# Four one-hot-picked tables instead of five, with the pick schedule retuned and the placement of picked vectors moved inside the round on ScalarE

A Trainium2 kernel in raw Bass, reviewed for correctness before it was run.

## The reference

~~~python
import numpy as np
import jax
import jax.numpy as jnp
def _softmax(x, axis=-1):
    return jax.nn.softmax(x, axis=axis)
def _gelu(x):
    return jax.nn.gelu(x, approximate=True)
def _silu(x):
    return jax.nn.silu(x)
def _sigmoid(x):
    return jax.nn.sigmoid(x)
def _layernorm(x, axis=-1, eps=1e-05):
    m = jnp.mean(x, axis=axis, keepdims=True)
    v = jnp.var(x, axis=axis, keepdims=True)
    return (x - m) / jnp.sqrt(v + eps)
def _scatter_add(tgt, idx, src, axis=0):
    return tgt.at[idx].add(src)
def _segment_sum(src, seg, n):
    return jax.ops.segment_sum(src, seg, n)
kernel_name = 'mk_dlrm_tower_d1_rec_r8_10e807'
def setup_inputs(seed: int=0):
    np.random.seed(seed)
    _w = jnp.asarray
    def _rec_inputs():
        import jax
        import jax.numpy as jnp
        _tk = jax.random.key(seed)
        ids = jnp.stack([jax.random.randint(jax.random.fold_in(_tk, 200 + f), (2048,), 0, v, jnp.int32) for f, v in enumerate([1000, 1250, 1250, 125000, 12500, 12500, 1250, 1000, 12500, 1250, 1250, 1250, 1250, 1250, 12500, 1000, 1000, 1250, 1250, 1250, 12500, 1000, 1250, 1250, 12500, 1000])], axis=1)
        tbl_0 = 0.05 * jax.random.normal(jax.random.fold_in(_tk, 500 + 0), (1000, 128), jnp.float32)
        tbl_1 = 0.05 * jax.random.normal(jax.random.fold_in(_tk, 500 + 1), (1250, 128), jnp.float32)
        tbl_2 = 0.05 * jax.random.normal(jax.random.fold_in(_tk, 500 + 2), (1250, 128), jnp.float32)
        tbl_3 = 0.05 * jax.random.normal(jax.random.fold_in(_tk, 500 + 3), (125000, 128), jnp.float32)
        tbl_4 = 0.05 * jax.random.normal(jax.random.fold_in(_tk, 500 + 4), (12500, 128), jnp.float32)
        tbl_5 = 0.05 * jax.random.normal(jax.random.fold_in(_tk, 500 + 5), (12500, 128), jnp.float32)
        tbl_6 = 0.05 * jax.random.normal(jax.random.fold_in(_tk, 500 + 6), (1250, 128), jnp.float32)
        tbl_7 = 0.05 * jax.random.normal(jax.random.fold_in(_tk, 500 + 7), (1000, 128), jnp.float32)
        tbl_8 = 0.05 * jax.random.normal(jax.random.fold_in(_tk, 500 + 8), (12500, 128), jnp.float32)
        tbl_9 = 0.05 * jax.random.normal(jax.random.fold_in(_tk, 500 + 9), (1250, 128), jnp.float32)
        tbl_10 = 0.05 * jax.random.normal(jax.random.fold_in(_tk, 500 + 10), (1250, 128), jnp.float32)
        tbl_11 = 0.05 * jax.random.normal(jax.random.fold_in(_tk, 500 + 11), (1250, 128), jnp.float32)
        tbl_12 = 0.05 * jax.random.normal(jax.random.fold_in(_tk, 500 + 12), (1250, 128), jnp.float32)
        tbl_13 = 0.05 * jax.random.normal(jax.random.fold_in(_tk, 500 + 13), (1250, 128), jnp.float32)
        tbl_14 = 0.05 * jax.random.normal(jax.random.fold_in(_tk, 500 + 14), (12500, 128), jnp.float32)
        tbl_15 = 0.05 * jax.random.normal(jax.random.fold_in(_tk, 500 + 15), (1000, 128), jnp.float32)
        tbl_16 = 0.05 * jax.random.normal(jax.random.fold_in(_tk, 500 + 16), (1000, 128), jnp.float32)
        tbl_17 = 0.05 * jax.random.normal(jax.random.fold_in(_tk, 500 + 17), (1250, 128), jnp.float32)
        tbl_18 = 0.05 * jax.random.normal(jax.random.fold_in(_tk, 500 + 18), (1250, 128), jnp.float32)
        tbl_19 = 0.05 * jax.random.normal(jax.random.fold_in(_tk, 500 + 19), (1250, 128), jnp.float32)
        tbl_20 = 0.05 * jax.random.normal(jax.random.fold_in(_tk, 500 + 20), (12500, 128), jnp.float32)
        tbl_21 = 0.05 * jax.random.normal(jax.random.fold_in(_tk, 500 + 21), (1000, 128), jnp.float32)
        tbl_22 = 0.05 * jax.random.normal(jax.random.fold_in(_tk, 500 + 22), (1250, 128), jnp.float32)
        tbl_23 = 0.05 * jax.random.normal(jax.random.fold_in(_tk, 500 + 23), (1250, 128), jnp.float32)
        tbl_24 = 0.05 * jax.random.normal(jax.random.fold_in(_tk, 500 + 24), (12500, 128), jnp.float32)
        tbl_25 = 0.05 * jax.random.normal(jax.random.fold_in(_tk, 500 + 25), (1000, 128), jnp.float32)
        _rk = jax.random.fold_in(_tk, 7)
        r_dense_features = -0.000520686 + 1.00062 * jax.random.normal(jax.random.fold_in(_rk, 101), (2048, 128), jnp.float32)
        W_top1 = 0.0405887 * jax.random.normal(jax.random.fold_in(_tk, 801), (607, 512), jnp.float32)
        W_top2 = 0.0441942 * jax.random.normal(jax.random.fold_in(_tk, 802), (512, 256), jnp.float32)
        W_top3 = 0.0625 * jax.random.normal(jax.random.fold_in(_tk, 803), (256, 1), jnp.float32)
        b_top1 = jnp.zeros((512,), jnp.float32)
        b_top2 = jnp.zeros((256,), jnp.float32)
        return (r_dense_features, ids, tbl_0, tbl_1, tbl_2, tbl_3, tbl_4, tbl_5, tbl_6, tbl_7, tbl_8, tbl_9, tbl_10, tbl_11, tbl_12, tbl_13, tbl_14, tbl_15, tbl_16, tbl_17, tbl_18, tbl_19, tbl_20, tbl_21, tbl_22, tbl_23, tbl_24, tbl_25, W_top1, b_top1, W_top2, b_top2, W_top3)
    r_dense_features, ids, tbl_0, tbl_1, tbl_2, tbl_3, tbl_4, tbl_5, tbl_6, tbl_7, tbl_8, tbl_9, tbl_10, tbl_11, tbl_12, tbl_13, tbl_14, tbl_15, tbl_16, tbl_17, tbl_18, tbl_19, tbl_20, tbl_21, tbl_22, tbl_23, tbl_24, tbl_25, W_top1, b_top1, W_top2, b_top2, W_top3 = _rec_inputs()
    def _L0_rec_setup():
        import jax, jax.numpy as jnp
        import numpy as np
        B, F, D = (2048, 26, 128)
        key = jax.random.key(seed)
        k1, k2 = jax.random.split(key)
        dense_features = jax.random.normal(k1, (B, D), dtype=jnp.float32)
        sparse_values = jax.random.normal(k2, (B, F, D), dtype=jnp.float32)
        return {'dense_features': dense_features, 'sparse_values': sparse_values}
    _L0_rec_all = _L0_rec_setup()
    _L0_rec_in = {k: v for k, v in _L0_rec_all.items() if k in ()}
    del _L0_rec_all
    return {'r_dense_features': r_dense_features, 'ids': ids, 'tbl_0': tbl_0, 'tbl_1': tbl_1, 'tbl_2': tbl_2, 'tbl_3': tbl_3, 'tbl_4': tbl_4, 'tbl_5': tbl_5, 'tbl_6': tbl_6, 'tbl_7': tbl_7, 'tbl_8': tbl_8, 'tbl_9': tbl_9, 'tbl_10': tbl_10, 'tbl_11': tbl_11, 'tbl_12': tbl_12, 'tbl_13': tbl_13, 'tbl_14': tbl_14, 'tbl_15': tbl_15, 'tbl_16': tbl_16, 'tbl_17': tbl_17, 'tbl_18': tbl_18, 'tbl_19': tbl_19, 'tbl_20': tbl_20, 'tbl_21': tbl_21, 'tbl_22': tbl_22, 'tbl_23': tbl_23, 'tbl_24': tbl_24, 'tbl_25': tbl_25, 'W_top1': W_top1, 'b_top1': b_top1, 'W_top2': W_top2, 'b_top2': b_top2, 'W_top3': W_top3}
def reference(r_dense_features, ids, tbl_0, tbl_1, tbl_2, tbl_3, tbl_4, tbl_5, tbl_6, tbl_7, tbl_8, tbl_9, tbl_10, tbl_11, tbl_12, tbl_13, tbl_14, tbl_15, tbl_16, tbl_17, tbl_18, tbl_19, tbl_20, tbl_21, tbl_22, tbl_23, tbl_24, tbl_25, W_top1, b_top1, W_top2, b_top2, W_top3):
    import jax
    import jax.numpy as jnp
    def _L0_rec_ref(dense_features, sparse_values):
        import jax, jax.numpy as jnp
        import numpy as np
        B, F, D = (2048, 26, 128)
        sd = jnp.einsum('bfd,bd->bf', sparse_values, dense_features)
        ss = jnp.einsum('bfd,bgd->bfg', sparse_values, sparse_values)
        iu, ju = jnp.triu_indices(F, k=1)
        pairs = ss[:, iu, ju]
        return jnp.concatenate([dense_features, sd, pairs], axis=1)
    e = jnp.stack([tbl_0[ids[:, 0]], tbl_1[ids[:, 1]], tbl_2[ids[:, 2]], tbl_3[ids[:, 3]], tbl_4[ids[:, 4]], tbl_5[ids[:, 5]], tbl_6[ids[:, 6]], tbl_7[ids[:, 7]], tbl_8[ids[:, 8]], tbl_9[ids[:, 9]], tbl_10[ids[:, 10]], tbl_11[ids[:, 11]], tbl_12[ids[:, 12]], tbl_13[ids[:, 13]], tbl_14[ids[:, 14]], tbl_15[ids[:, 15]], tbl_16[ids[:, 16]], tbl_17[ids[:, 17]], tbl_18[ids[:, 18]], tbl_19[ids[:, 19]], tbl_20[ids[:, 20]], tbl_21[ids[:, 21]], tbl_22[ids[:, 22]], tbl_23[ids[:, 23]], tbl_24[ids[:, 24]], tbl_25[ids[:, 25]]], axis=1)
    z = _L0_rec_ref(r_dense_features, e)
    z = z.reshape(z.shape[0], -1)
    h = jnp.concatenate([z, r_dense_features], axis=1)
    h = jnp.maximum(h @ W_top1 + b_top1, 0.0)
    h = jnp.maximum(h @ W_top2 + b_top2, 0.0)
    y = h @ W_top3
    return y
_drawn_inputs = setup_inputs
def setup_inputs(seed=0):
    import zlib
    import numpy as np
    out = dict(_drawn_inputs(seed))
    spreads = {'b_top1': (0.0, 0.1), 'b_top2': (0.0, 0.1)}
    factors = {}
    for name, (base, spread) in spreads.items():
        noise = np.random.default_rng([zlib.crc32(name.encode()), seed]).standard_normal(out[name].shape)
        drawn = base * np.exp(spread * noise) if base else spread * noise
        out[name] = jnp.asarray(drawn.astype(out[name].dtype))
    for name, factor in factors.items():
        out[name] = (out[name] * factor).astype(out[name].dtype)
    return out
~~~

## The kernel before

This version passed the check below.

~~~python
import concourse.bass as bass
from concourse import mybir
from contextlib import ExitStack
F32 = mybir.dt.float32
BF16 = mybir.dt.bfloat16
F16 = mybir.dt.float16
I32 = mybir.dt.int32
ACT = mybir.ActivationFunctionType
ALU = mybir.AluOpType
P = 128
TABLES = 26
VECS = TABLES + 1
SLOTS = 32
SHIFTS = (VECS - 1) // 2
PAIRS = VECS * SHIFTS
VECS_PER_CHUNK = 9
CHUNKS = VECS // VECS_PER_CHUNK
CHUNK = VECS_PER_CHUNK * SHIFTS
QUADS = P // 4
PER_FILL = 4
FILLS = QUADS // PER_FILL
PICKED = [0, 7, 15, 16, 21]
ROWS = 1000
PARTS = 8
ROWS_PER_PART = ROWS // PARTS
SPLIT = 3
GATHERED = [f for f in range(TABLES) if f not in PICKED]
DENSE = len(GATHERED)
ORDER = [*GATHERED, TABLES, *PICKED]
GROUP = 4
GROUPS = [list(range(g, min(g + GROUP, DENSE + 1))) for g in range(0, DENSE + 1, GROUP)]
NG = len(GROUPS)
NP = len(PICKED)
EARLY = 3
TURN_GAPS = (NG + 1) // 2
GAPS = TURN_GAPS + 4
GRAM_GAP, PAIRS_GAP, L1_GAP, L2_GAP = range(TURN_GAPS, GAPS)
PICKS = NP * PARTS * SPLIT
PICK_SHARES = [5] * (TURN_GAPS - 1) + [9, 25, 8, 4]
PICK_SHARES.append(PICKS // 2 - sum(PICK_SHARES))
PICK_AT = [sum((PICK_SHARES * 2)[:k]) for k in range(2 * GAPS + 1)]
def picks_complete(s, *gaps):
    per_table = PARTS * SPLIT
    return [k for g in gaps for k in range(NP)
            if PICK_AT[s * GAPS + g] < (k + 1) * per_table <= PICK_AT[s * GAPS + g + 1]]
SPLIT_ORDER = [(k, a) for k0 in range(0, NP, 2) for a in range(SPLIT) for k in range(k0, min(k0 + 2, NP))]
TAKEN_ORDER = [(k, a) for k, a in SPLIT_ORDER if a < SPLIT - 1]
def pair_rows():
    rows = []
    for v in range(VECS):
        for k in range(1, SHIFTS + 1):
            a, b = sorted((ORDER[v], ORDER[(v + k) % VECS]))
            if b == TABLES:
                rows.append(P + a)
            else:
                rows.append(P + TABLES + a * TABLES - a * (a + 1) // 2 + b - a - 1)
    return rows
def dlrm_tower(nc, dense, ids, picked_ids, tables, w1_pairs, w1_dense, b1, w2, b2, w3, eye, row_of, out):
    B = dense.shape[0]
    TILES = B // P
    ROUNDS = TILES // 2
    WIDE = 2 * P
    H1, H2 = w2.shape
    M1, M2 = H1 // P, H2 // P
    dense_v = dense.rearrange("(p t) d -> p t d", t=TILES)
    ids_v = ids.rearrange("(p t) f -> p t f", t=TILES)
    out_v = out.rearrange("b o -> o b")
    ctx = ExitStack()
    with ctx:
        def sb(name, shape, dt=F32):
            return ctx.enter_context(nc.sbuf_tensor(name, shape, dt))
        def pb(name, shape):
            return ctx.enter_context(nc.psum_tensor(name, shape, F32))
        def sem(name):
            return ctx.enter_context(nc.semaphore(name))
        ident = sb("ident", [P, P])
        rowid = sb("rowid", [ROWS_PER_PART, PARTS])
        w1p = sb("w1p", [CHUNK, CHUNKS, H1])
        w1d2 = sb("w1d2", [P, 2, H1])
        w1d = sb("w1d", [P, H1])
        w2s = sb("w2s", [P, M1, H2])
        w3s = sb("w3s", [P, M2])
        b1s = sb("b1s", [P, M1])
        b2s = sb("b2s", [P, M2])
        idx = [sb(f"idx{s}", [P, TABLES], I32) for s in range(2)]
        rows = [sb(f"rows{s}", [P, DENSE + 1, P]) for s in range(2)]
        vecs = [sb(f"vecs{s}", [P, P, SLOTS]) for s in range(2)]
        blocks = sb("blocks", [P, QUADS, VECS])
        dots = sb("dots", [P, VECS + SHIFTS, SLOTS])
        packed = sb("packed", [P, PAIRS])
        pairs = sb("pairs", [CHUNK, CHUNKS, P])
        h1 = sb("h1", [P, M1, P])
        h2 = sb("h2", [P, M2, P])
        y = sb("y", [1, P, TILES])
        idb = sb("idb", [ROWS_PER_PART, NP, WIDE], I32)
        idh = sb("idh", [ROWS_PER_PART, NP, WIDE], F16)
        onehot = [sb(f"onehot{k}", [ROWS_PER_PART, PARTS, WIDE], BF16) for k in range(NP)]
        parts = [sb(f"parts{k}", [ROWS_PER_PART, PARTS, SPLIT, P], BF16) for k in range(NP)]
        picks = sb("picks", [P, NP, WIDE])
        left = [onehot[k][:, :, :].bitcast(F32) for k in range(NP)]
        shifted = dots[:, :, :].rearrange("p a b -> p (a b)")
        shifted = bass.AP(tensor=shifted.tensor, offset=shifted.offset + SLOTS,
                          ap=[list(shifted.ap[0]), [SLOTS + 1, VECS], [SLOTS, SHIFTS]])
        turned = [pb(f"turned{b}", [P, GROUP, P]) for b in range(2)]
        gram = [pb(f"gram{b}", [P, 512]) for b in range(2)]
        picked = [pb(f"picked{b}", [P, 512]) for b in range(2)]
        small = pb("small", [P, 512])
        pre1 = pb("pre1", [P, M1, P])
        pairs_ps = small[0:CHUNK, 0:CHUNKS * P].rearrange("p (c s) -> p c s", c=CHUNKS)
        pre2 = small[:, 0:M2 * P].rearrange("p (m s) -> p m s", m=M2)
        y_ps = small[0:1, CHUNKS * P:(CHUNKS + 1) * P]
        eye_landed = sem("eye_landed")
        rowid_landed = sem("rowid_landed")
        weights_landed = sem("weights_landed")
        table_landed = [sem(f"table_landed{k}") for k in range(NP)]
        part_split = sem("part_split")
        part_taken = sem("part_taken")
        early_ids_landed = sem("early_ids_landed")
        late_ids_landed = sem("late_ids_landed")
        ids_cast = sem("ids_cast")
        onehot_ready = [sem(f"onehot_ready{k}") for k in range(NP)]
        picked_full = [sem(f"picked_full{b}") for b in range(2)]
        picked_kept = [sem(f"picked_kept{b}") for b in range(2)]
        placed = sem("placed")
        idx_landed = [sem(f"idx_landed{s}") for s in range(2)]
        dense_landed = [sem(f"dense_landed{s}") for s in range(2)]
        rows_landed = [[sem(f"rows_landed{s}_{g}") for g in range(NG)] for s in range(2)]
        rows_used = [sem(f"rows_used{s}") for s in range(2)]
        gathers_begun = sem("gathers_begun")
        w1d_summed = sem("w1d_summed")
        pads_zeroed = sem("pads_zeroed")
        turned_full = [sem(f"turned_full{b}") for b in range(2)]
        turned_kept = [sem(f"turned_kept{b}") for b in range(2)]
        gram_full = [sem(f"gram_full{b}") for b in range(2)]
        gram_kept = [sem(f"gram_kept{b}") for b in range(2)]
        dots_ready = sem("dots_ready")
        packed_ready = sem("packed_ready")
        pairs_full = sem("pairs_full")
        pairs_kept = sem("pairs_kept")
        pre1_full = sem("pre1_full")
        h1_ready = sem("h1_ready")
        pre2_full = sem("pre2_full")
        h2_ready = sem("h2_ready")
        y_full = sem("y_full")
        y_kept = sem("y_kept")
        stored = sem("stored")
        WEIGHT_DMAS = 6
        PICK_USES = [(NP + 1) // 2, NP // 2]
        LATE = NP - EARLY
        def load_picked_ids(eng, first, last, r, landed):
            src = picked_ids[first:last, r, :]
            src = bass.AP(tensor=src.tensor, offset=src.offset, ap=[[0, ROWS_PER_PART]] + [list(a) for a in src.ap])
            eng.dma_start(idb[:, first:last, :], src).then_inc(landed, 16)
        block = ctx.enter_context(nc.Block())
        @block.sync
        def _(sp):
            def load_tile(i, s):
                sp.wait_ge(rows_used[s], i + 1)
                sp.dma_start(idx[s][:, :], ids_v[:, i * 2 + s, :]).then_inc(idx_landed[s], 16)
                sp.dma_start(rows[s][:, DENSE, :], dense_v[:, i * 2 + s, :]).then_inc(dense_landed[s], 16)
            def load_table(k):
                src = tables[PICKED[k]].rearrange("(p c) d -> p c d", c=PARTS)
                sp.dma_start(left[k], src).then_inc(table_landed[k], 16)
            def round_(i, builds_early):
                sp.wait_ge(onehot_ready[NP - 1], i + 1)
                load_picked_ids(sp, EARLY, NP, i + 1, late_ids_landed)
                load_tile(i + 1, 0)
                load_tile(i + 1, 1)
                if builds_early:
                    sp.wait_ge(onehot_ready[EARLY - 1], i + 2)
                    load_picked_ids(sp, 0, EARLY, i + 2, early_ids_landed)
            load_table(0)
            load_tile(0, 0)
            for k in range(1, NP):
                load_table(k)
            sp.dma_start(rowid[:, :], row_of).then_inc(rowid_landed, 16)
            load_picked_ids(sp, 0, EARLY, 0, early_ids_landed)
            load_picked_ids(sp, EARLY, NP, 0, late_ids_landed)
            sp.dma_start(ident[:, :], eye).then_inc(eye_landed, 16)
            load_tile(0, 1)
            sp.dma_start(w1d2[:, :, :], w1_dense.rearrange("(a p) n -> p a n", a=2)).then_inc(weights_landed, 16)
            sp.dma_start(w1p[:, :, :], w1_pairs.rearrange("(c p) n -> p c n", c=CHUNKS)).then_inc(weights_landed, 16)
            sp.dma_start(w2s[:, :, :], w2.rearrange("(c p) n -> p c n", p=P)).then_inc(weights_landed, 16)
            with nc.allow_non_contiguous_dma(reason="a few hundred words, once"):
                sp.dma_start(b1s[:, :], b1.rearrange("(c p) -> p c", p=P)).then_inc(weights_landed, 16)
                sp.dma_start(b2s[:, :], b2.rearrange("(c p) -> p c", p=P)).then_inc(weights_landed, 16)
                sp.dma_start(w3s[:, :], w3.rearrange("(c p) o -> p (c o)", p=P)).then_inc(weights_landed, 16)
            sp.wait_ge(onehot_ready[EARLY - 1], 1)
            load_picked_ids(sp, 0, EARLY, 1, early_ids_landed)
            with sp.Fori(0, ROUNDS - 2) as i:
                round_(i, True)
            round_(ROUNDS - 2, False)
            sp.wait_ge(y_kept, 1 + TILES)
            sp.dma_start(out_v, y[:, :, :].rearrange("o p t -> o (p t)")).then_inc(stored, 16)
            sp.wait_ge(stored, 16)
        @block.gpsimd
        def _(pool):
            for free in (*rows_used, *turned_kept, *gram_kept, *picked_kept, dots_ready, y_kept):
                pool.sem_inc(free, 1)
            with pool.Fori(0, ROUNDS) as i:
                for s in range(2):
                    pool.wait_ge(idx_landed[s], (i + 1) * 16)
                    pool.sem_inc(gathers_begun, 1)
                    for g, group in enumerate(GROUPS):
                        for v in group:
                            if v != DENSE:
                                f = ORDER[v]
                                pool.indirect_dma_start(
                                    rows[s][:, v, :], None, tables[f],
                                    bass.IndirectOffsetOnAxis(ap=idx[s][:, f:f + 1], axis=0),
                                ).then_inc(rows_landed[s][g], 16)
        def keep_turned(eng, copy, i, s, bank):
            for g, group in enumerate(GROUPS):
                r = s * NG + g
                if r % 2 == bank:
                    eng.wait_ge(turned_full[bank], i * NG + (r // 2 + 1))
                    dst = vecs[s][:, :, group[0]:group[-1] + 1].rearrange("p (q j) v -> p v j q", j=4)
                    src = turned[bank][:, 0:len(group), :].rearrange("p v (j q) -> p v j q", j=4)
                    copy(dst, src).then_inc(turned_kept[bank], 1)
        def keep_gram(eng, copy, i, s, quadrants):
            for n in range(FILLS):
                eng.wait_ge(gram_full[n % 2], i * FILLS + (s * FILLS // 2 + n // 2 + 1))
                if n == 0:
                    eng.wait_ge(dots_ready, i * 2 + (1 + s))
                for j in quadrants:
                    src = gram[n % 2][32 * j:32 * j + 32, 0:PER_FILL * 4 * VECS]
                    src = src.rearrange("p (q j v) -> p q j v", j=4, v=VECS)[:, :, j, :]
                    last = copy(blocks[32 * j:32 * j + 32, n * PER_FILL:(n + 1) * PER_FILL, :], src)
                last.then_inc(gram_kept[n % 2], 1)
        @block.scalar
        def _(act):
            for k, a in SPLIT_ORDER:
                if a == 0:
                    act.wait_ge(table_landed[k], 16)
                else:
                    act.wait_ge(part_taken, TAKEN_ORDER.index((k, a - 1)) + 1)
                nc.scalar.copy(parts[k][:, :, a, :], left[k]).then_inc(part_split, 1)
            def keep_picked(k, n):
                b = k % 2
                act.wait_ge(picked_full[b], n * PICK_USES[b] + (k // 2 + 1))
                nc.scalar.copy(picks[:, k, :], picked[b][:, 0:WIDE]).then_inc(picked_kept[b], 1)
            def round_(i, picks_next):
                for b in range(2):
                    act.wait_ge(picked_kept[b], i * PICK_USES[b] + (1 + PICK_USES[b]))
                for s in range(2):
                    dst = vecs[s][:, :, DENSE + 1:VECS].rearrange("p (q j) v -> p v j q", j=4)
                    src = picks[:, :, s * P:(s + 1) * P].rearrange("p v (j q) -> p v j q", j=4)
                    nc.scalar.copy(dst, src).then_inc(placed, 1)
                for s in range(2):
                    keep_turned(act, nc.scalar.copy, i, s, 1)
                    if picks_next:
                        for k in picks_complete(s, *range(TURN_GAPS)):
                            keep_picked(k, i + 1)
                    keep_gram(act, nc.scalar.copy, i, s, (0, 1))
                    if picks_next:
                        for k in picks_complete(s, GRAM_GAP):
                            keep_picked(k, i + 1)
                    act.wait_ge(dots_ready, i * 2 + (1 + s + 1))
                    nc.scalar.copy(packed[:, :].rearrange("p (v k) -> p v k", k=SHIFTS),
                                   shifted).then_inc(packed_ready, 1)
                    act.wait_ge(pairs_full, i * 2 + (s + 1))
                    nc.scalar.copy(pairs[:, :, :], pairs_ps).then_inc(pairs_kept, 1)
                    act.wait_ge(pre1_full, i * 2 + (s + 1))
                    for m in range(M1):
                        nc.scalar.activation(h1[:, m, :], pre1[:, m, :], ACT.Relu,
                                             bias=b1s[:, m:m + 1]).then_inc(h1_ready, 1)
                    if picks_next:
                        for k in picks_complete(s, PAIRS_GAP, L1_GAP):
                            keep_picked(k, i + 1)
                    act.wait_ge(pre2_full, i * 2 + (s + 1))
                    for m in range(M2):
                        nc.scalar.activation(h2[:, m, :], pre2[:, m, :], ACT.Relu,
                                             bias=b2s[:, m:m + 1]).then_inc(h2_ready, 1)
                    if picks_next:
                        for k in picks_complete(s, L2_GAP):
                            keep_picked(k, i + 1)
                    act.wait_ge(y_full, i * 2 + (s + 1))
                    nc.scalar.copy(y[:, :, bass.ds(i * 2 + s, 1)],
                                   y_ps.rearrange("o (p t) -> o p t", t=1)).then_inc(y_kept, 1)
            for k in range(NP):
                keep_picked(k, 0)
            act.wait_ge(weights_landed, 16 * WEIGHT_DMAS)
            with act.Fori(0, ROUNDS - 1) as i:
                round_(i, True)
            round_(ROUNDS - 1, False)
        @block.vector
        def _(dve):
            for s in range(2):
                nc.vector.memset(vecs[s][:, :, VECS:SLOTS], 0.0).then_inc(pads_zeroed, 1)
            def take(k, a):
                dve.wait_ge(part_split, SPLIT_ORDER.index((k, a)) + 1)
                nc.vector.tensor_tensor(left[k], left[k], parts[k][:, :, a, :],
                                        ALU.subtract).then_inc(part_taken, 1)
            def build(k, n, landed, casts):
                dve.wait_ge(landed, n * 16 + 16)
                if isinstance(n, int) and n == 0:
                    dve.wait_ge(part_split, SPLIT_ORDER.index((k, SPLIT - 1)) + 1)
                else:
                    b = k % 2
                    dve.wait_ge(picked_full[b], (n - 1) * PICK_USES[b] + (k // 2 + 1))
                nc.vector.tensor_copy(idh[:, k, :], idb[:, k, :]).then_inc(ids_cast, 1)
                dve.wait_ge(ids_cast, casts + 1)
                for c in range(PARTS):
                    last = nc.vector.tensor_scalar(onehot[k][:, c, :], idh[:, k, :], rowid[:, c:c + 1], None,
                                                   ALU.is_equal)
                last.then_inc(onehot_ready[k], 1)
            def round_(i, picks_next, builds_early):
                for s in range(2):
                    keep_turned(dve, nc.vector.tensor_copy, i, s, 0)
                    keep_gram(dve, nc.vector.tensor_copy, i, s, (2, 3))
                    for b in range(2):
                        dve.wait_ge(gram_kept[b], i * (2 * FILLS) + (1 + (s + 1) * FILLS))
                    by_vec = blocks[:, :, :].rearrange("p q v -> p v q")
                    nc.vector.transpose(dots[:, 0:VECS, :], by_vec)
                    nc.vector.transpose(dots[:, VECS:VECS + SHIFTS, :], by_vec[:, 0:SHIFTS, :]).then_inc(dots_ready, 1)
                    if s == 0 and picks_next:
                        for k in range(EARLY, NP):
                            build(k, i + 1, late_ids_landed, i * NP + (NP + EARLY + k - EARLY))
                    if s == 1 and builds_early:
                        for k in range(EARLY):
                            build(k, i + 2, early_ids_landed, i * NP + (NP + EARLY + LATE + k))
            for at, (k, a) in enumerate(TAKEN_ORDER):
                take(k, a)
                if at == 0:
                    dve.wait_ge(rowid_landed, 16)
                if a == SPLIT - 2 and k % 2 and k > 1:
                    for done in (k - 3, k - 2):
                        build(done, 0, early_ids_landed if done < EARLY else late_ids_landed, done)
            for k in range((NP - 1) // 2 * 2 - (2 if NP % 2 else 0), NP):
                build(k, 0, early_ids_landed if k < EARLY else late_ids_landed, k)
            dve.wait_ge(weights_landed, 16 * WEIGHT_DMAS)
            nc.vector.tensor_tensor(w1d[:, :], w1d2[:, 0, :], w1d2[:, 1, :], ALU.add).then_inc(w1d_summed, 1)
            for k in range(EARLY):
                build(k, 1, early_ids_landed, NP + k)
            with dve.Fori(0, ROUNDS - 2) as i:
                round_(i, True, True)
            round_(ROUNDS - 2, True, False)
            round_(ROUNDS - 1, False, False)
        @block.tensor
        def _(pe):
            def pick(n, first, last):
                for at in range(first, last):
                    k, (c, a) = at // (PARTS * SPLIT), divmod(at % (PARTS * SPLIT), SPLIT)
                    b = k % 2
                    begins, ends = at % (PARTS * SPLIT) == 0, (at + 1) % (PARTS * SPLIT) == 0
                    if begins:
                        pe.wait_ge(onehot_ready[k], n + 1)
                        pe.wait_ge(picked_kept[b], n * PICK_USES[b] + (1 + k // 2))
                    product = nc.tensor.matmul(picked[b][:, 0:WIDE], parts[k][:, c, a, :], onehot[k][:, c, :],
                                               start=begins, stop=ends)
                    if ends:
                        product.then_inc(picked_full[b], 1)
            def round_(i, picks_next):
                for s in range(2):
                    def gap(g):
                        if picks_next:
                            pick(i + 1, PICK_AT[s * GAPS + g], PICK_AT[s * GAPS + g + 1])
                    for g, group in enumerate(GROUPS):
                        r = s * NG + g
                        n = sum(v != DENSE for v in group)
                        if n:
                            pe.wait_ge(rows_landed[s][g], i * (16 * n) + 16 * n)
                        if DENSE in group:
                            pe.wait_ge(dense_landed[s], i * 16 + 16)
                        pe.wait_ge(turned_kept[r % 2], i * NG + (1 + r // 2))
                        for k, v in enumerate(group):
                            last = nc.tensor.transpose(turned[r % 2][:, k, :], rows[s][:, v, :], ident[:, :])
                        last.then_inc(turned_full[r % 2], 1)
                        if g % 2 or g == NG - 1:
                            gap(g // 2)
                    for b in range(2):
                        used = len([r for r in range((s + 1) * NG) if r % 2 == b])
                        pe.wait_ge(turned_kept[b], i * NG + (1 + used))
                    pe.wait_ge(placed, i * 2 + (s + 1))
                    four = vecs[s][:, :, :].rearrange("p (q j) v -> p q j v", j=4)
                    for n in range(FILLS):
                        pe.wait_ge(gram_kept[n % 2], i * (2 * FILLS) + (1 + s * FILLS + n // 2 * 2))
                        for k in range(PER_FILL):
                            q = n * PER_FILL + k
                            last = nc.tensor.matmul(
                                gram[n % 2][:, k * 4 * VECS:(k + 1) * 4 * VECS],
                                four[:, q, :, :].rearrange("p j v -> p (j v)"), four[:, q, :, 0:VECS],
                                start=True, stop=True)
                            if q == 0:
                                last.then_inc(rows_used[s], 1)
                        last.then_inc(gram_full[n % 2], 1)
                    gap(GRAM_GAP)
                    pe.wait_ge(packed_ready, i * 2 + (s + 1))
                    pe.wait_ge(y_kept, i * 2 + (1 + s))
                    for c in range(CHUNKS):
                        last = nc.tensor.transpose(pairs_ps[:, c, :], packed[:, c * CHUNK:(c + 1) * CHUNK], ident[:, :])
                    last.then_inc(pairs_full, 1)
                    gap(PAIRS_GAP)
                    pe.wait_ge(pairs_kept, i * 2 + (s + 1))
                    dense_t = vecs[s][:, :, DENSE].rearrange("p (q j) -> p j q", j=4)
                    for m in range(M1):
                        nc.tensor.matmul(pre1[:, m, :], w1d[:, m * P:(m + 1) * P], dense_t,
                                         start=True, stop=False)
                        for c in range(CHUNKS):
                            last = nc.tensor.matmul(pre1[:, m, :], w1p[:, c, m * P:(m + 1) * P], pairs[:, c, :],
                                                    start=False, stop=(c == CHUNKS - 1))
                    last.then_inc(pre1_full, 1)
                    gap(L1_GAP)
                    for m in range(M2):
                        for c in range(M1):
                            if m == 0:
                                pe.wait_ge(h1_ready, i * (2 * M1) + (s * M1 + c + 1))
                            last = nc.tensor.matmul(pre2[:, m, :], w2s[:, c, m * P:(m + 1) * P], h1[:, c, :],
                                                    start=(c == 0), stop=(c == M1 - 1))
                    last.then_inc(pre2_full, 1)
                    gap(L2_GAP)
                    pe.wait_ge(h2_ready, i * (2 * M2) + (s + 1) * M2)
                    for c in range(M2):
                        last = nc.tensor.matmul(y_ps, w3s[:, c:c + 1], h2[:, c, :], start=(c == 0), stop=(c == M2 - 1))
                    last.then_inc(y_full, 1)
            pick(0, 0, PICKS)
            pe.wait_ge(eye_landed, 16)
            pe.wait_ge(weights_landed, 16 * WEIGHT_DMAS)
            pe.wait_ge(w1d_summed, 1)
            pe.wait_ge(pads_zeroed, 2)
            with pe.Fori(0, ROUNDS - 1) as i:
                round_(i, True)
            round_(ROUNDS - 1, False)
def kernel(**inputs):
    import numpy as _np
    import concourse.bacc as _bacc
    from concourse import mybir as _mybir
    from concourse.bass_utils import run_bass_kernel_spmd as _run
    x = {name: _np.asarray(a) for name, a in inputs.items()}
    w1 = x["W_top1"]
    given = {"dense": x["r_dense_features"], "ids": x["ids"]}
    given |= {f"table{f}": x[f"tbl_{f}"] for f in range(TABLES)}
    rounds = x["ids"].shape[0] // (2 * P)
    given["picked_ids"] = x["ids"][:, PICKED].reshape(P, rounds, 2, NP).transpose(3, 1, 2, 0).reshape(NP, rounds, 2 * P)
    given |= {"w1_pairs": w1[_np.array(pair_rows())],
              "w1_dense": _np.concatenate([w1[:P], w1[-P:]]),
              "b1": x["b_top1"], "w2": x["W_top2"], "b2": x["b_top2"], "w3": x["W_top3"],
              "eye": _np.eye(P, dtype=_np.float32),
              "row_of": _np.arange(ROWS, dtype=_np.float32).reshape(ROWS_PER_PART, PARTS)}
    nc = _bacc.Bacc("TRN2", target_bir_lowering=False, num_devices=1)
    aps, arrays = {}, {}
    for name, a in given.items():
        a = _np.ascontiguousarray(a)
        arrays[f"in_{name}"] = a
        aps[name] = nc.dram_tensor(f"in_{name}", a.shape, _mybir.dt.from_np(a.dtype), kind="ExternalInput").ap()
    out = nc.dram_tensor("out_y", (x["ids"].shape[0], 1), _mybir.dt.float32, kind="ExternalOutput").ap()
    dlrm_tower(nc, aps["dense"], aps["ids"], aps["picked_ids"], [aps[f"table{f}"] for f in range(TABLES)], aps["w1_pairs"],
               aps["w1_dense"], aps["b1"], aps["w2"], aps["b2"], aps["w3"], aps["eye"], aps["row_of"],
               out)
    r = _run(nc, [arrays], core_ids=[0])
    return r.results[0]["out_y"]
~~~

## The change

Table 21 leaves the set looked up by one-hot matmuls and joins the indirect gathers, so TensorE has 96 pick matmuls per round instead of 120. `EARLY` and `PICK_SHARES` are retuned so the remaining picks fill the gaps of a round. On ScalarE the two copies that place picked vectors into `vecs` no longer both run at the head of the round. Tile 0's copy follows its turned groups and tile 1's follows the first Gram evacuation, which lets the first PSUM evacuations start sooner.

~~~diff
--- before.py
+++ after.py
@@ -18,9 +18,9 @@
 CHUNK = VECS_PER_CHUNK * SHIFTS
 QUADS = P // 4
 PER_FILL = 4
 FILLS = QUADS // PER_FILL
-PICKED = [0, 7, 15, 16, 21]
+PICKED = [0, 7, 15, 16]
 ROWS = 1000
 PARTS = 8
 ROWS_PER_PART = ROWS // PARTS
 SPLIT = 3
@@ -30,14 +30,14 @@
 GROUP = 4
 GROUPS = [list(range(g, min(g + GROUP, DENSE + 1))) for g in range(0, DENSE + 1, GROUP)]
 NG = len(GROUPS)
 NP = len(PICKED)
-EARLY = 3
+EARLY = 2
 TURN_GAPS = (NG + 1) // 2
 GAPS = TURN_GAPS + 4
 GRAM_GAP, PAIRS_GAP, L1_GAP, L2_GAP = range(TURN_GAPS, GAPS)
 PICKS = NP * PARTS * SPLIT
-PICK_SHARES = [5] * (TURN_GAPS - 1) + [9, 25, 8, 4]
+PICK_SHARES = [5] * (TURN_GAPS - 1) + [6, 18, 4, 4]
 PICK_SHARES.append(PICKS // 2 - sum(PICK_SHARES))
 PICK_AT = [sum((PICK_SHARES * 2)[:k]) for k in range(2 * GAPS + 1)]
 def picks_complete(s, *gaps):
     per_table = PARTS * SPLIT
@@ -239,20 +239,24 @@
                 b = k % 2
                 act.wait_ge(picked_full[b], n * PICK_USES[b] + (k // 2 + 1))
                 nc.scalar.copy(picks[:, k, :], picked[b][:, 0:WIDE]).then_inc(picked_kept[b], 1)
             def round_(i, picks_next):
-                for b in range(2):
-                    act.wait_ge(picked_kept[b], i * PICK_USES[b] + (1 + PICK_USES[b]))
-                for s in range(2):
+                def place(s):
                     dst = vecs[s][:, :, DENSE + 1:VECS].rearrange("p (q j) v -> p v j q", j=4)
                     src = picks[:, :, s * P:(s + 1) * P].rearrange("p v (j q) -> p v j q", j=4)
                     nc.scalar.copy(dst, src).then_inc(placed, 1)
                 for s in range(2):
                     keep_turned(act, nc.scalar.copy, i, s, 1)
+                    if s == 0:
+                        for b in range(2):
+                            act.wait_ge(picked_kept[b], i * PICK_USES[b] + (1 + PICK_USES[b]))
+                        place(0)
                     if picks_next:
                         for k in picks_complete(s, *range(TURN_GAPS)):
                             keep_picked(k, i + 1)
                     keep_gram(act, nc.scalar.copy, i, s, (0, 1))
+                    if s == 0:
+                        place(1)
                     if picks_next:
                         for k in picks_complete(s, GRAM_GAP):
                             keep_picked(k, i + 1)
                     act.wait_ge(dots_ready, i * 2 + (1 + s + 1))
~~~

## The check

The check is the build for the chip, then a run in the instruction-level simulator with its race detector on. The run must end, and the outputs must be finite and agree with the reference within bounds. The ways it can end:

A. it passes
B. a data race: two accesses to the same memory (SBUF, PSUM or DRAM) that nothing orders, a PSUM bank conflict among them
C. a semaphore race: a wait that different increments can meet, or an increment or clear that is not ordered with a wait and can change what the wait sees
D. deadlock or hang: instructions wait on each other for ever, whether the build finds the cycle, the simulator stops, or the run times out
E. NaN or inf turns up in an output or on the way
F. wrong values: finite, but they differ from the reference by more than the check allows
G. a read of memory that was never written or still holds another tile's data, or an access out of bounds
H. the build refuses the kernel: no space, an operand or instruction that the hardware rules do not allow, or a check of the builder such as low-precision accumulation
I. the chip stops the program with an error

## The review, before the run

**Derived constants.** NP=4, DENSE=22 and DENSE+1=23, so there are still six groups, the last being [20,21,22]. NG=6, TURN_GAPS=3 and GAPS=7 are unchanged. `PICK_SHARES` becomes [5,5,6,18,4,4,6], which sums to 48. `PICK_AT` is 0,5,10,16,34,38,42,48,53,58,64,82,86,90,96. Tables finish at 24 (s=0 Gram gap), 48 (s=0 L2), 72 (s=1 Gram) and 96 (s=1 L2). ScalarE calls `keep_picked` after each of those gaps, once per table. `PICK_USES` is [2,2].

**`picks` overwritten before tile 1 is placed.** This is the least trusted place. `place(1)` now runs after `keep_gram` of s=0. The only `keep_picked` calls ahead of it come from `picks_complete(0, *range(TURN_GAPS))`, which covers 0..16 and is empty. The first overwrite is `keep_picked(0, i + 1)`, issued right after `place(1)`.

That write-after-read has only ScalarE's program order behind it. `picked_full[0]` comes from a pick that does not depend on `placed` reaching 2i+2. ScalarE is a strict FIFO, and the later copy reads its source after the earlier copy's reads, so the bytes are safe. The residual risk is a detector that wants a semaphore here too.

The read-after-write direction is covered by `act.wait_ge(picked_kept[b], i * PICK_USES[b] + (1 + PICK_USES[b]))`. It needs 3 at i=0: one seed plus two keeps per bank.

**`vecs` reuse.** Both placements follow the previous round's `y_full` wait, which comes after TensorE's last read of either `vecs`. Picked columns 23..26, turned columns 0..22 and pads 27..31 are disjoint and cover all 32.

**`placed`.** TensorE waits for 2i+1, then 2i+2. `place(0)` precedes ScalarE's `keep_gram`, and TensorE's transposes never wait on `placed`. The move makes no cycle.

**Pick banks.**
- Table 0 needs `picked_kept[0]` at 2(i+1)+1, complete by the end of the previous round.
- Table 1 starts at 24 and needs the keep of old table 3, also from the previous round.
- Tables 2 and 3 need the keeps made at s=0 Gram and s=0 L2, both earlier than their starts at 48 and 72.

**One-hots.**
- Early builds 0 and 1 for round i+2 run in VectorE's s=1 and wait for picks that finish in s=0.
- Late builds 2 and 3 for round i+1 run after s=0's transposes. TensorE first wants `onehot_ready[2]` in s=1 gap 0.
- VectorE needs nothing from TensorE's s=1 for those builds, so there is no cycle.

**`ids_cast`.** Startup makes 4 casts, then 2. Round i uses 4i+6, 4i+7, 4i+8 and 4i+9. These are consecutive and match the build order.

**Startup with an even NP.** `TAKEN_ORDER` ends at (3,1), which builds tables 0 and 1. The closing loop is `range(2, 4)`. Every table is built exactly once, after its third split.

**Index loads.** SP waits `onehot_ready[1]` before the early reload and `onehot_ready[3]` before the late one. Each load has landed and been consumed before the next is issued. The slices 0:2 and 2:4 cover `idb`.

**Gathers.** The last group's wait is `i * (16 * n) + 16 * n` with n=2, plus the dense DMA. `rows` grows by 512 bytes per buffer, and `onehot` and `parts` shrink by more. `GROUP` of 4×128 fp32 still fits one bank, and all eight banks are used as before.

**Layout and numerics.** `ORDER` drives the gathers, the dense column and `pair_rows`, so the weight permutation follows. The remaining picked tables all have 1000 rows. Ids below 1000 are exact in fp16. Table 21 through a gather is exact.

Chances: A 0.80, B 0.10, C 0.02, D 0.03, E 0.005, F 0.02, G 0.01, H 0.01, I 0.005.
Forecast: A.

## The result

The version failed with a data race.

~~~text
RaceCondition: Single-core race (core 0)
WRITE(picks) without proper synchronization with prior op READ(picks) which is Activation instruction #37, but this WRITE is only synchronized with Activation instructions through #32.
Prior Instruction I-393 : ACT TensorCopy out=[dt.float32@vecs1_set+23:[[4096, 128], [1, 4], [32, 4], [128, 32]]] in=[dt.float32@picks_set+128:[[1024, 128], [256, 4], [1, 128]]]  update:S[placed]++1
Current Instruction I-401 : ACT TensorCopy wait:S[picked_full0]>=R[Activation_tmp_398] out=[dt.float32@picks_set:[[1024, 128], [1, 256]]] in=[dt.float32@picked0_set:[[512, 128], [1, 256]]]  update:S[picked_kept0]++1
~~~

## The repair

A later version passed the same check. Against the failing version:

~~~diff
--- before.py
+++ after.py
@@ -238,6 +238,8 @@
             def keep_picked(k, n):
                 b = k % 2
                 act.wait_ge(picked_full[b], n * PICK_USES[b] + (k // 2 + 1))
+                if not (isinstance(n, int) and n == 0):
+                    act.wait_ge(placed, n * 2)
                 nc.scalar.copy(picks[:, k, :], picked[b][:, 0:WIDE]).then_inc(picked_kept[b], 1)
             def round_(i, picks_next):
                 def place(s):
~~~

## Why

The fault is a write after a read on ScalarE with no semaphore wait that orders the two. `place(1)` reads `picks[:, :, P:2 * P]` for all four tables. Right behind it, `picks_complete(0, GRAM_GAP)` yields table 0, and `keep_picked(0, i + 1)` writes the whole of `picks[:, 0, :]`. The two overlap in table 0's second half. The tool shows the same pair: a read at `picks_set+128` into `vecs1_set+23`, then a write of 256 elements at `picks_set`.

The only wait between that read and that write is on `picked_full[0]`, so the question is what that increment says about ScalarE's progress. It comes from pick 23 of round i+1. `PICK_AT` runs 0, 5, 10, 16, 34, so pick 23 lies in the s=0 Gram gap.

In TensorE's order, the last wait before pick 23 that tells of ScalarE is the one for Gram fill 7: `pe.wait_ge(gram_kept[n % 2], i * (2 * FILLS) + (1 + s * FILLS + n // 2 * 2))`. At i=0, s=0, n=7 the bound is 7, which is the seed plus fills 1, 3 and 5 kept by two engines. TensorE has therefore seen ScalarE only through its copies for fill 5.

Counting ScalarE copies from the start of the kernel into the first trip gives the tool's numbers:

- The splits are 12 and the first `keep_picked` calls are 4, which makes 16.
- `keep_turned` for s=0, bank 1, adds 3, and `place(0)` is #20.
- `keep_gram` makes two copies per fill. Fill 5 ends at #32, fill 6 is #33 and #34, and fill 7 is #35 and #36.
- `place(1)` is #37.

So the write is "only synchronized with Activation instructions through #32", while the read is "Activation instruction #37".

The earlier version had no such wait either. It was ordered by position: both placements headed the round, before `keep_turned` and all of `keep_gram`. TensorE's waits on `turned_kept` and `gram_kept`, followed by ScalarE's waits on `gram_full` and `picked_full`, formed a round trip that covered both reads. Moving `place(1)` behind `keep_gram` took it out of that chain. `place(0)` at #20 is still inside it.

The repair adds `act.wait_ge(placed, n * 2)` before the copy in `keep_picked`. Each placement carries `.then_inc(placed, 1)`, and two run per round. With n = i + 1 the bound 2(i + 1) is reached only when `place(1)` of round i has completed. The wait cannot hang, because both increments belong to copies earlier in ScalarE's own stream.

The guard `if not (isinstance(n, int) and n == 0)` skips the first fill, when nothing has been placed. For tables 1 to 3 the wait adds nothing, because by then ScalarE has waited for `pairs_full`, which follows its `packed` copy and so `place(1)`. This is a cure: the write now depends on the completion of the read.

The smaller `PICKED`, `EARLY = 2` and the new `PICK_SHARES` did not cause the fault. With the old shares, gaps 0 to 2 ended at 19 and the Gram gap at 44, so table 0 finished in that same gap.

What the evidence leaves open is how often, if ever, the bytes would actually be spoiled.

## On a chip

Nothing shown settles whether the chip would spoil these bytes. The Trainium skill's PSUM page calls ScalarE's queue strict FIFO and its "ScalarE: Activation LUTs" page says back-to-back ACTIVATEs overlap by about 93 ns, but no page measures a same-engine write after read. Whether the later copy could overtake the earlier read is not known from these pages; only the checker is shown to object.

## The review in hindsight

The review named the exact pair and the cause, then chose A. It called the place the least trusted, listed `keep_picked(0, i + 1)` as "issued right after `place(1)`", and wrote: "That write-after-read has only ScalarE's program order behind it." It even added that "The residual risk is a detector that wants a semaphore here too", and gave B 0.10.

The step that misled the forecast was: "ScalarE is a strict FIFO, and the later copy reads its source after the earlier copy's reads, so the bytes are safe." In-order issue was taken as ordering, although the check includes a race detector. Whether the bytes survive was not the whole question.

The code held evidence on what this kernel does for same-engine hazards. VectorE's `build` increments `ids_cast` on its own copy and then does `dve.wait_ge(ids_cast, casts + 1)`. ScalarE itself waits on `picked_kept`, which only its own copies and the seed raise, before it reads `picks`. The review cited that wait for the read-after-write direction and accepted that the opposite direction had none.

Tracing `picked_full[0]` back to TensorE's fill-7 wait would have shown ScalarE known only through fill 5, five copies short of `place(1)`.

## What to carry to other kernels

When an instruction is moved later in its engine's stream, redo the ordering of every buffer it reads or writes, including against later accesses on the same engine. An old order may have rested on a round trip through another engine that no longer covers the new position. Trace the next writer's wait back to the last instruction of this engine that it proves complete, and count whether that lies at or after the read. If it falls short, program order alone did not satisfy this race detector; a wait on the reader's own completion semaphore did.
